# Interleaving of the next head group's row-maximum matmuls with the score and value matmuls in `attention_c`

A Trainium2 kernel in raw Bass, reviewed for correctness before it was run.

## The reference

~~~python
import numpy as np
import jax
import jax.numpy as jnp
def _softmax(x, axis=-1):
    return jax.nn.softmax(x, axis=axis)
def _gelu(x):
    return jax.nn.gelu(x, approximate=True)
def _silu(x):
    return jax.nn.silu(x)
def _sigmoid(x):
    return jax.nn.sigmoid(x)
def _layernorm(x, axis=-1, eps=1e-05):
    m = jnp.mean(x, axis=axis, keepdims=True)
    v = jnp.var(x, axis=axis, keepdims=True)
    return (x - m) / jnp.sqrt(v + eps)
def _scatter_add(tgt, idx, src, axis=0):
    return tgt.at[idx].add(src)
def _segment_sum(src, seg, n):
    return jax.ops.segment_sum(src, seg, n)
kernel_name = 'mk_xattn_ffn_d2_seqx_r4_27e445'
def setup_inputs(seed: int=0):
    np.random.seed(seed)
    _w = jnp.asarray
    def _rec_inputs():
        import jax
        import jax.numpy as jnp
        _rk = jax.random.key(seed)
        x = -0.0003929 + 0.9999 * jax.random.normal(jax.random.fold_in(_rk, 1), (4, 512, 256), jnp.float32)
        _lenS = 512 - jax.random.randint(jax.random.fold_in(_rk, 7), (4,), 0, max(1, 512 // 4) + 1, jnp.int32)
        _lenS2 = 1601 - jax.random.randint(jax.random.fold_in(_rk, 8), (4,), 0, max(1, 1601 // 4) + 1, jnp.int32)
        _ctx_1024P = jax.random.normal(jax.random.fold_in(_rk, 11), (4, 16, 256), jnp.float32)
        _ctx_1024c = jax.random.dirichlet(jax.random.fold_in(_rk, 511), 0.3 * jnp.ones((16,), jnp.float32), (4, 1601))
        _ctx_1024t = jnp.einsum('bsk,bkd->bsd', _ctx_1024c, _ctx_1024P)
        _ctx_1024t = _ctx_1024t * jax.lax.rsqrt(jnp.mean(jnp.square(_ctx_1024t)) + 1e-12) * 0.953939
        ctx_1024 = 2.81802e-05 + 1.00001 * (_ctx_1024t + 0.3 * jax.random.normal(jax.random.fold_in(_rk, 611), (4, 1601, 256), jnp.float32))
        _validS = jnp.arange(512)[None, :] < _lenS[:, None]
        _validS2 = jnp.arange(1601)[None, :] < _lenS2[:, None]
        _causal = jnp.tril(jnp.ones((512, 512), dtype=bool))
        mask_Bx1xSxS2_ik1 = jnp.where(jnp.broadcast_to(_validS2[:, None, None, :], (4, 1, 512, 1601)), 1, 0).astype(jnp.int32)
        return (x, ctx_1024, mask_Bx1xSxS2_ik1)
    x, ctx_1024, mask_Bx1xSxS2_ik1 = _rec_inputs()
    def _L0_xattn_setup():
        import jax, jax.numpy as jnp
        import numpy as np
        D_MODEL = 256
        key = jax.random.key(seed)
        ks = jax.random.split(key, 8)
        B, S, D = (8, 512, D_MODEL)
        scale = 1.0 / np.sqrt(D)
        return {'x1': jax.random.normal(ks[0], (B, S, D), dtype=jnp.float32), 'x2': jax.random.normal(ks[1], (B, S, D), dtype=jnp.float32), 'Wq': jax.random.normal(ks[2], (D, D), dtype=jnp.float32) * scale, 'bq': jnp.zeros((D,), dtype=jnp.float32), 'Wk': jax.random.normal(ks[3], (D, D), dtype=jnp.float32) * scale, 'bk': jnp.zeros((D,), dtype=jnp.float32), 'Wv': jax.random.normal(ks[4], (D, D), dtype=jnp.float32) * scale, 'bv': jnp.zeros((D,), dtype=jnp.float32)}
    _L0_xattn_all = _L0_xattn_setup()
    _L0_xattn_in = {k: v for k, v in _L0_xattn_all.items() if k in ('Wq', 'bq', 'Wk', 'bk', 'Wv', 'bv')}
    del _L0_xattn_all
    def _L0_ffn_setup():
        import jax, jax.numpy as jnp
        import numpy as np
        B, N, DIM = (2, 512, 256)
        HEADS, DIM_HEAD, EXPERTS = (8, 64, 8)
        SCALE = DIM_HEAD ** (-0.5)
        key = jax.random.key(seed)
        ks = jax.random.split(key, 6)
        dim_inner = HEADS * DIM_HEAD
        return {'x': jax.random.normal(ks[0], (B, N, DIM), jnp.float32), 'w_q': jax.random.normal(ks[1], (DIM, dim_inner), jnp.float32) * 0.02, 'w_k': jax.random.normal(ks[2], (DIM, dim_inner), jnp.float32) * 0.02, 'w_gate': jax.random.normal(ks[3], (DIM, HEADS * EXPERTS), jnp.float32) * 0.02, 'value_experts': jax.random.normal(ks[4], (EXPERTS, HEADS, DIM, DIM_HEAD), jnp.float32) * 0.02, 'output_experts': jax.random.normal(ks[5], (EXPERTS, HEADS, DIM_HEAD, DIM), jnp.float32) * 0.02}
    _L0_ffn_all = _L0_ffn_setup()
    _L0_ffn_in = {k: v for k, v in _L0_ffn_all.items() if k in ('w_q', 'w_k', 'w_gate', 'value_experts', 'output_experts')}
    del _L0_ffn_all
    def _L1_xattn_setup():
        import jax, jax.numpy as jnp
        import numpy as np
        EMBED = 256
        HEADS = 16
        HEAD_DIM = EMBED // HEADS
        B, S = (4, 512)
        key = jax.random.key(seed)
        ks = jax.random.split(key, 13)
        std = 1.0 / np.sqrt(EMBED)
        inp = {'q': jax.random.normal(ks[0], (B, S, EMBED), jnp.float32), 'k': jax.random.normal(ks[1], (B, S, EMBED), jnp.float32), 'v': jax.random.normal(ks[2], (B, S, EMBED), jnp.float32), 'mask': jax.random.randint(ks[3], (B, 1, S, S), 0, 2, jnp.int32), 'wq_w': jax.random.normal(ks[4], (EMBED, EMBED), jnp.float32) * std, 'wq_b': jax.random.normal(ks[5], (EMBED,), jnp.float32) * std, 'wk_w': jax.random.normal(ks[6], (EMBED, EMBED), jnp.float32) * std, 'wk_b': jax.random.normal(ks[7], (EMBED,), jnp.float32) * std, 'wv_w': jax.random.normal(ks[8], (EMBED, EMBED), jnp.float32) * std, 'wv_b': jax.random.normal(ks[9], (EMBED,), jnp.float32) * std, 'fo_w': jax.random.normal(ks[10], (EMBED, EMBED), jnp.float32) * std, 'fo_b': jax.random.normal(ks[11], (EMBED,), jnp.float32) * std}
        return inp
    _L1_xattn_all = _L1_xattn_setup()
    _L1_xattn_in = {k: v for k, v in _L1_xattn_all.items() if k in ('wq_w', 'wq_b', 'wk_w', 'wk_b', 'wv_w', 'wv_b', 'fo_w', 'fo_b')}
    del _L1_xattn_all
    def _L1_ffn_setup():
        import jax, jax.numpy as jnp
        import numpy as np
        TOP_K = 8
        NUM_EXPERTS = 32
        CAPACITY = 256
        key = jax.random.key(seed)
        k1, k2, k3, k4 = jax.random.split(key, 4)
        B, S, H, E, F = (2, 256, 256, NUM_EXPERTS, 192)
        return {'hidden_states': jax.random.normal(k1, (B, S, H), dtype=jnp.float32), 'gate_weight': jax.random.normal(k2, (E, H), dtype=jnp.float32) * 0.02, 'gate_up_proj': jax.random.normal(k3, (E, 2 * F, H), dtype=jnp.float32) * 0.02, 'down_proj': jax.random.normal(k4, (E, H, F), dtype=jnp.float32) * 0.02}
    _L1_ffn_all = _L1_ffn_setup()
    _L1_ffn_in = {k: v for k, v in _L1_ffn_all.items() if k in ('gate_weight', 'gate_up_proj', 'down_proj')}
    del _L1_ffn_all
    return {'x': x, 'ctx_1024': ctx_1024, 'mask_Bx1xSxS2_ik1': mask_Bx1xSxS2_ik1, 'L0_xattn_Wq': _L0_xattn_in['Wq'], 'L0_xattn_bq': _L0_xattn_in['bq'], 'L0_xattn_Wk': _L0_xattn_in['Wk'], 'L0_xattn_bk': _L0_xattn_in['bk'], 'L0_xattn_Wv': _L0_xattn_in['Wv'], 'L0_xattn_bv': _L0_xattn_in['bv'], 'L0_ffn_w_q': _L0_ffn_in['w_q'], 'L0_ffn_w_k': _L0_ffn_in['w_k'], 'L0_ffn_w_gate': _L0_ffn_in['w_gate'], 'L0_ffn_value_experts': _L0_ffn_in['value_experts'], 'L0_ffn_output_experts': _L0_ffn_in['output_experts'], 'L1_xattn_wq_w': _L1_xattn_in['wq_w'], 'L1_xattn_wq_b': _L1_xattn_in['wq_b'], 'L1_xattn_wk_w': _L1_xattn_in['wk_w'], 'L1_xattn_wk_b': _L1_xattn_in['wk_b'], 'L1_xattn_wv_w': _L1_xattn_in['wv_w'], 'L1_xattn_wv_b': _L1_xattn_in['wv_b'], 'L1_xattn_fo_w': _L1_xattn_in['fo_w'], 'L1_xattn_fo_b': _L1_xattn_in['fo_b'], 'L1_ffn_gate_weight': _L1_ffn_in['gate_weight'], 'L1_ffn_gate_up_proj': _L1_ffn_in['gate_up_proj'], 'L1_ffn_down_proj': _L1_ffn_in['down_proj']}
def reference(x, ctx_1024, mask_Bx1xSxS2_ik1, L0_xattn_Wq, L0_xattn_bq, L0_xattn_Wk, L0_xattn_bk, L0_xattn_Wv, L0_xattn_bv, L0_ffn_w_q, L0_ffn_w_k, L0_ffn_w_gate, L0_ffn_value_experts, L0_ffn_output_experts, L1_xattn_wq_w, L1_xattn_wq_b, L1_xattn_wk_w, L1_xattn_wk_b, L1_xattn_wv_w, L1_xattn_wv_b, L1_xattn_fo_w, L1_xattn_fo_b, L1_ffn_gate_weight, L1_ffn_gate_up_proj, L1_ffn_down_proj):
    import jax
    import jax.numpy as jnp
    def _L0_xattn_ref(x1, x2, Wq, bq, Wk, bk, Wv, bv):
        import jax, jax.numpy as jnp
        import numpy as np
        D_MODEL = 256
        q1 = jnp.einsum('bsd,de->bse', x1, Wq) + bq
        k2 = jnp.einsum('bsd,de->bse', x2, Wk) + bk
        v2 = jnp.einsum('bsd,de->bse', x2, Wv) + bv
        scale = 1.0 / np.sqrt(q1.shape[-1]).astype(np.float32)
        scores = jnp.einsum('bqd,bkd->bqk', q1, k2) * scale
        probs = jax.nn.softmax(scores, axis=-1)
        return jnp.einsum('bqk,bkd->bqd', probs, v2)
    def _L0_ffn_ref(x, w_q, w_k, w_gate, value_experts, output_experts):
        import jax, jax.numpy as jnp
        import numpy as np
        B, N, DIM = (2, 512, 256)
        HEADS, DIM_HEAD, EXPERTS = (8, 64, 8)
        SCALE = DIM_HEAD ** (-0.5)
        b, n, _ = x.shape
        q = (x @ w_q).reshape(b, n, HEADS, DIM_HEAD).transpose(0, 2, 1, 3)
        k = (x @ w_k).reshape(b, n, HEADS, DIM_HEAD).transpose(0, 2, 1, 3)
        gates = jax.nn.sigmoid((x @ w_gate).reshape(b, n, HEADS, EXPERTS).transpose(0, 2, 1, 3))
        sel = jnp.argmax(gates, axis=-1)
        gm = jax.nn.one_hot(sel, EXPERTS, dtype=x.dtype) * gates
        values = jnp.einsum('bhne,ehdk,bnd->bhnk', gm, value_experts, x)
        sim = jnp.einsum('bhid,bhjd->bhij', q * SCALE, k)
        causal_mask = jnp.triu(jnp.ones((n, n), dtype=bool), 1)
        sim = jnp.where(causal_mask, jnp.finfo(sim.dtype).min, sim)
        attn = jax.nn.softmax(sim, axis=-1)
        out = jnp.einsum('bhij,bhjk->bhik', attn, values)
        out = jnp.einsum('bhne,ehkd,bhnk->bhnd', gm, output_experts, out)
        return out.sum(axis=1)
    def _L1_xattn_ref(q, k, v, mask, wq_w, wq_b, wk_w, wk_b, wv_w, wv_b, fo_w, fo_b):
        import jax, jax.numpy as jnp
        import numpy as np
        EMBED = 256
        HEADS = 16
        HEAD_DIM = EMBED // HEADS
        B, S = (4, 512)
        N = q.shape[0]
        qp = (q @ wq_w.T + wq_b).reshape(N, -1, HEADS, HEAD_DIM)
        kp = (k @ wk_w.T + wk_b).reshape(N, -1, HEADS, HEAD_DIM)
        vp = (v @ wv_w.T + wv_b).reshape(N, -1, HEADS, HEAD_DIM)
        energy = jnp.einsum('nqhd,nkhd->nhqk', qp, kp)
        energy = jnp.where(mask == 0, jnp.float32(-1e+20), energy)
        attention = jax.nn.softmax(energy / np.float32(np.sqrt(EMBED)), axis=3)
        out = jnp.einsum('nhql,nlhd->nqhd', attention, vp).reshape(N, -1, EMBED)
        return out @ fo_w.T + fo_b
    def _L1_ffn_ref(hidden_states, gate_weight, gate_up_proj, down_proj):
        import jax, jax.numpy as jnp
        import numpy as np
        TOP_K = 8
        NUM_EXPERTS = 32
        CAPACITY = 256
        B, S, H = hidden_states.shape
        E = gate_weight.shape[0]
        N = B * S
        x = hidden_states.reshape(N, H)
        logits = x @ gate_weight.T
        probs = jax.nn.softmax(logits.astype(jnp.float32), axis=-1)
        topw, topi = jax.lax.top_k(probs, TOP_K)
        topw = topw / topw.sum(-1, keepdims=True)
        topw = topw.astype(x.dtype)
        flat_e = topi.reshape(-1)
        flat_w = topw.reshape(-1)
        flat_x = jnp.repeat(x, TOP_K, axis=0)
        oh = jax.nn.one_hot(flat_e, E, dtype=jnp.int32)
        pos = (jnp.cumsum(oh, axis=0) * oh).sum(-1) - 1
        buf = jnp.zeros((E, CAPACITY, H), x.dtype).at[flat_e, pos].set(flat_x, mode='drop')
        gu = jnp.einsum('ech,efh->ecf', buf, gate_up_proj)
        gate, up = jnp.split(gu, 2, axis=-1)
        h = jax.nn.silu(gate) * up
        eo = jnp.einsum('ecf,ehf->ech', h, down_proj)
        tok_out = eo.at[flat_e, pos].get(mode='fill', fill_value=0)
        out = (tok_out * flat_w[:, None]).reshape(N, TOP_K, H).sum(1)
        return out.reshape(B, S, H)
    x = x + _L0_xattn_ref(_layernorm(x, axis=-1), ctx_1024, L0_xattn_Wq, L0_xattn_bq, L0_xattn_Wk, L0_xattn_bk, L0_xattn_Wv, L0_xattn_bv)
    x = x + _L0_ffn_ref(_layernorm(x, axis=-1), L0_ffn_w_q, L0_ffn_w_k, L0_ffn_w_gate, L0_ffn_value_experts, L0_ffn_output_experts)
    x = x + _L1_xattn_ref(_layernorm(x, axis=-1), ctx_1024, ctx_1024, mask_Bx1xSxS2_ik1, L1_xattn_wq_w, L1_xattn_wq_b, L1_xattn_wk_w, L1_xattn_wk_b, L1_xattn_wv_w, L1_xattn_wv_b, L1_xattn_fo_w, L1_xattn_fo_b)
    x = x + _L1_ffn_ref(_layernorm(x, axis=-1), L1_ffn_gate_weight, L1_ffn_gate_up_proj, L1_ffn_down_proj)
    return x
_drawn_inputs = setup_inputs
def setup_inputs(seed=0):
    import zlib
    import numpy as np
    out = dict(_drawn_inputs(seed))
    spreads = {'L0_xattn_bq': (0.0, 0.507), 'L0_xattn_bk': (0.0, 0.8), 'L0_xattn_bv': (0.0, 0.1)}
    factors = {'L0_ffn_w_q': 8.0,
     'L0_ffn_w_k': 8.0,
     'L0_ffn_w_gate': 5.69,
     'L0_ffn_value_experts': 5.394,
     'L0_ffn_output_experts': 5.367,
     'L1_xattn_wq_b': 8.0,
     'L1_xattn_wk_b': 8.0,
     'L1_ffn_gate_weight': 8.0,
     'L1_ffn_gate_up_proj': 8.0,
     'L1_ffn_down_proj': 8.0}
    for name, (base, spread) in spreads.items():
        noise = np.random.default_rng([zlib.crc32(name.encode()), seed]).standard_normal(out[name].shape)
        drawn = base * np.exp(spread * noise) if base else spread * noise
        out[name] = jnp.asarray(drawn.astype(out[name].dtype))
    for name, factor in factors.items():
        out[name] = (out[name] * factor).astype(out[name].dtype)
    return out
~~~

## The kernel before

This version passed the check below.

Parts that the change does not touch are left out, as marked.

~~~python
from contextlib import ExitStack, contextmanager
import numpy as np
import concourse.bass as bass
from concourse import mybir
ALU = mybir.AluOpType
ACT = mybir.ActivationFunctionType
AX_X = mybir.AxisListType.X
F32 = mybir.dt.float32
BF16 = mybir.dt.bfloat16
I32 = mybir.dt.int32
P = 128
NB, S, D = 4, 512, 256
SK = 1601
NT = S // P
NC = D // P
NKT = -(-SK // P)
KW = [min(P, SK - P * i) for i in range(NKT)]
BANK = 512
NKC = -(-SK // BANK)
KC = [min(BANK, SK - BANK * i) for i in range(NKC)]
MC = [402, 400, 400, 399]
MO = [0, 402, 802, 1202]
EPS = 1e-5
SCALE_A = float(D) ** -0.5
HB, DB, EB = 8, 64, 8
SCALE_B = float(DB) ** -0.5
NJ = EB // 2
HC, DC = 16, 16
SCALE_C = float(D) ** -0.5
NG, GH = 4, 4
NS = 3
VW = 32
TERMS = [(0, 0), (0, 1), (0, 2), (1, 0), (1, 1), (2, 0)]
KROWS = len(TERMS) * DC
MASKED = -1e20
ED, KD = 32, 8
CAP, FD = 256, 192
NSLOT = ED * CAP
NTOK = NB * S
SPARE = S + NTOK
WEIGHT, TOKEN = D, D + ED
ROW = TOKEN + 1
NE = 6
NO = 4
AHEAD = 5
FIRST_WEIGHTS = 4
ZFILL = NSLOT // S
TWO_ONES = float(np.array(0x3F803F80, np.uint32).view(np.float32))
class Build:
# ... lines 50 to 52 left out
    def sb(self, ctx, name, shape, dt=F32):
        return ctx.enter_context(self.nc.sbuf_tensor(name, shape, dt))
    def sem(self, name):
        s = self.ctx.enter_context(self.nc.semaphore(name))
# ... lines 57 to 524 left out
def attention_b(k, A, b):
# ... lines 526 to 533 left out
    EARLY = HB * NT - 6
    SC = [(1, 384), (2, 0), (1, 0), (0, 0)]
    ORDER = [3, 1, 0, 2]
    DONE = [1, 2, 4, 4]
    OFF = [0, 512, 896, 1152]
    POFF = [0, P, 3 * P, 6 * P]
    with ExitStack() as own:
# ... lines 541 to 568 left out
        def _(pe):
# ... lines 570 to 611 left out
            def gates(h):
# ... lines 613 to 619 left out
                for j in range(NJ):
# ... lines 621 to 625 left out
                    pe.matmul(ps[:, 3 + j % 2, :], k.sel[:, j, :], gT[:, :], start=True, stop=True).then_inc(sel_mm, 1)
            def values(h):
                pe.wait_ge(ev_a, 2 * h + 2)
                pe.wait_ge(ev_v, 6 * h + 1)
# ... lines 630 to 662 left out
            for h in range(HB):
# ... lines 664 to 666 left out
                out(h - 1, 1)
                values(h)
                gates(h)
            for j in range(NJ):
# ... lines 671 to 796 left out
def context_c(k, A):
# ... lines 798 to 800 left out
    NST = NG + 2
# ... lines 802 to 837 left out
            for r in range(NB):
                for i in range(ZFILL // NB):
                    g.dma_start(parts[ZFILL // NB * r + i], k.xr[:, :, :].rearrange("p t d -> p (t d)")).then_inc(k.scattered, 16)
                g.wait_ge(v_ev, NKT * (r + 1))
                full = vf[:, r % 2, 0:NKT - 1, :]
                g.tensor_tensor(full, full, k.bvC[:, :].unsqueeze(1).to_broadcast([P, NKT - 1, D]), ALU.add).then_inc(v_full, 1)
                g.wait_ge(v_full, r + 1)
                tail = vf[0:KW[-1], r % 2, NKT - 1, :]
                g.tensor_tensor(tail, tail, k.bvC[0:KW[-1], :], ALU.add).then_inc(v_tail, 1)
                g.wait_ge(v_tail, r + 1)
        @block.tensor
        def _(pe):
            for r in range(NB):
                pe.wait_ge(ld_ctxT[r % 2], 16 * (r // 2 + 1))
                for m in range(NC):
                    for i in range(NKC):
                        if r + m:
                            pe.wait_ge(k_ev, NKC * (NC * r + m - 1) + i + 1)
                        for c in range(NC):
                            mm = pe.matmul(ps[:, i, 0:KC[i]], k.wkC[:, c, m * P:(m + 1) * P],
                                           ctxT[:, r % 2, c, i * BANK:i * BANK + KC[i]], start=c == 0, stop=c == NC - 1)
                        mm.then_inc(k_mm, 1)
                for i in range(NKT):
                    n = NKT * r + i
                    if n >= 4:
                        pe.wait_ge(v_ev, n - 3)
                    for c in range(NC):
                        mm = pe.matmul(ps[0:KW[i], 4 + n % 4, 0:D], ctxT[:, r % 2, c, i * P:i * P + KW[i]], k.wvC[:, c, :],
                                       start=c == 0, stop=c == NC - 1)
                    mm.then_inc(v_mm, 1)
        @block.scalar
        def _(act):
            for r in range(NB):
                for m in range(NC):
                    if r:
                        act.wait_ge(split_k, 4 * (NC * (r - 1) + m + 1) - 2)
                    for i in range(NKC):
                        act.wait_ge(k_mm, NKC * (NC * r + m) + i + 1)
                        nc.scalar.activation(kf[:, m, i * BANK:i * BANK + KC[i]], ps[:, i, 0:KC[i]], ACT.Identity,
                                             bias=k.bkC[:, m:m + 1]).then_inc(k_ev, 1)
                if r >= 2:
                    act.wait_ge(stored[r % 2], 16 * NST * (r // 2))
                for i in range(NKT):
                    n = NKT * r + i
                    act.wait_ge(v_mm, n + 1)
                    nc.scalar.copy(vf[0:KW[i], r % 2, i, :], ps[0:KW[i], 4 + n % 4, 0:D]).then_inc(v_ev, 1)
        @block.vector
        def _(v):
            at = 0
            for r in range(NB):
                if r >= 2:
                    v.wait_ge(stored[r % 2], 16 * NST * (r // 2))
                for m in range(NC):
                    v.wait_ge(k_ev, NKC * (NC * r + m + 1))
                    if at >= 8:
                        v.wait_ge(split_k, at - 4)
                    at = split3(v, split_k, at, kf[:, m, :], [k3[:, r % 2, i, m, :] for i in range(3)], rest[:, m % 2, :])
def attention_c(k, A, b):
    nc, ps = k.nc, k.ps
    n = NormSems(k, "nc")
    ld_maskN = [k.sem(f"c_ld_maskN{i}") for i in range(2)]
    ld_maskT = [k.sem(f"c_ld_maskT{i}") for i in range(2)]
    stored = [k.sem(f"c_stored{i}") for i in range(NC)]
    (ld_v, v_ev, q_mm, q_ev, split_q, biasN, biasT, tail) = (
        k.sem("c_" + x) for x in ("ld_v", "v_ev", "q_mm", "q_ev", "split_q", "biasN", "biasT", "tail"))
    ld_k = [k.sem(f"d_ld_k{i}") for i in range(NS)]
    ld_q = [k.sem(f"d_ld_q{i}") for i in range(NS)]
    (ld_m, mx_mm, mx_v, neg, split_m, m_turned, m_row, s_mm, exped, pv_mm, acc_ev, acc_turned, o_rec,
     o_nat, o_turned, oT_a, oT_v, f_mm, f_ev, xb_done, ones) = (
        k.sem("d_" + x) for x in (
            "ld_m", "mx_mm", "mx_v", "neg", "split_m", "m_turned", "m_row", "s_mm", "exp", "pv_mm",
            "acc_ev", "acc_turned", "o_rec", "o_nat", "o_turned", "oT_a", "oT_v", "f_mm", "f_ev", "xb", "ones"))
    NU = NT * GH * NKC
    def banks(g):
        return (5, 6, 0, 1) if g == 0 else (5, 6)
    with ExitStack() as own:
        kS = k.sb(own, "kS", [P, NS, GH, SK + SK % 2], BF16)
        qS = k.sb(own, "qS", [P, NS, GH, S], BF16)
        mp = k.sb(own, "d_mp", [P, NT, GH, NKC])
        m1 = k.sb(own, "d_m1", [P, 2, NT * GH])
        m3 = k.sb(own, "d_m3", [P, NT, 3, GH], BF16)
        mrow = k.sb(own, "d_mrow", [3 * GH, S], BF16)
        prob = k.sb(own, "d_prob", [P, 2, GH, S])
        acc = k.sb(own, "d_acc", [P, S])
        rec = k.sb(own, "d_rec", [P, NT, GH])
        oN = k.sb(own, "d_oN", [P, NT, D])
        oT = k.sb(own, "d_oT", [P, NC, S])
        xb = k.sb(own, "d_xb", [P, NT, D])
        maskN = k.sb(own, "maskN", [P, NT, SK], BF16)
        maskT = k.sb(own, "maskT", [P, NKT, S], BF16)
        vaug = k.sb(own, "vaug", [P, NKT, HC, VW])
        q3 = k.sb(own, "c_q3", [P, 3, NC, S], BF16)
        rawN = k.sb(own, "c_rawN", [P, 2, SK], I32)
        rawT = k.sb(own, "c_rawT", [P, 2, 2, S], I32)
        qf, rest = oT, oN[:, :, :].rearrange("p t d -> p (t d)").rearrange("p (c s) -> p c s", c=NC)
        vf = prob[:, :, :, :].rearrange("p a h s -> p (a h s)")[:, 0:NKT * D].rearrange("p (t d) -> p t d", d=D)
        block = own.enter_context(nc.Block())
        pairs = [(i, min(2, NKT - i)) for i in range(0, NKT, 2)]
        def load_q(eng, g):
            r = 0
            for w in (3, 2, 1):
                eng.dma_start(qS[r * DC:(r + w) * DC, g % NS, :, :], k.q_parts[g, 0:w].rearrange(
                    "j (d h) s -> (j d) h s", h=GH)).then_inc(ld_q[g % NS], 16)
                r += w
        @block.sync
        def _(sp):
            def load_k(g):
                r = 0
                for i, w in ((0, 3), (1, 2), (2, 1)):
                    for j in range(w):
                        sp.dma_start(kS[(r + j) * DC:(r + j + 1) * DC, g % NS, :, 0:SK], k.k_parts[bass.ds(b, 1), g, i].rearrange(
                            "a (d h) s -> d (a h) s", h=GH)).then_inc(ld_k[g % NS], 16)
                    r += w
            def load_maskN(t):
                sp.dma_start(rawN[:, t % 2, :], A["mask"][bass.ds(b, 1), t * P:(t + 1) * P].rearrange(
                    "a p s -> p (a s)")).then_inc(ld_maskN[t % 2], 16)
            load_maskN(0)
            load_k(0)
            sp.wait_ge(ld_q[0], 48)
            load_maskN(1)
            sp.wait_ge(biasN, 1)
            load_maskN(2)
            sp.dma_start(vf[:, 0:NKT - 1, :], k.v_all[bass.ds(b, 1), :, 0:NKT - 1, :].rearrange("a p t d -> p (a t) d")).then_inc(ld_v, 16)
            sp.dma_start(vf[0:KW[-1], NKT - 1, :], k.v_all[bass.ds(b, 1), 0:KW[-1], NKT - 1, :].rearrange("a p d -> p (a d)")).then_inc(ld_v, 16)
            for j, (i, w) in enumerate(pairs):
                if j == 2:
                    sp.wait_ge(biasN, 2)
                    load_maskN(3)
                if j == 3:
                    load_k(1)
                    load_q(sp, 1)
                if j >= 2:
                    sp.wait_ge(biasT, j - 1)
                rows = KW[i + w - 1]
                sp.dma_start(rawT[0:rows, j % 2, 0:w, :], A["maskT"][bass.ds(b, 1), i * P:i * P + (w - 1) * P + rows].rearrange(
                    "a (w p) s -> p (a w) s", w=w)).then_inc(ld_maskT[j % 2], 16)
            for g in range(NG):
                sp.wait_ge(m_row, g + 1)
                for i in range(3):
                    sp.dma_start(qS[KROWS + i:KROWS + i + 1, g % NS, :, :],
                                 mrow[i * GH:(i + 1) * GH, :]).then_inc(ld_m, 16)
                if g == 0:
                    sp.wait_ge(stored[1], 32)
                    load_k(2)
                    load_q(sp, 2)
                elif g + NS - 1 < NG:
                    sp.wait_ge(s_mm, 2 * NKT * g)
                    load_k(g + NS - 1)
                    load_q(sp, g + NS - 1)
        @block.gpsimd
        def _(g):
            norm_gpsimd(g, n)
            for i in range(NS):
                g.memset(kS[KROWS:KROWS + 3, i, :, :].rearrange("p h s -> p (h s)").bitcast(F32), TWO_ONES).then_inc(ones, 1)
            g.wait_ge(ones, NS)
            g.tensor_tensor(xb[:, :, :], k.x[:, :, :], k.boC[:, :].unsqueeze(1).to_broadcast([P, NT, D]),
                            ALU.add).then_inc(xb_done, 1)
            g.memset(vaug[:, :, :, DC:DC + 1], 1.0).then_inc(tail, 1)
            g.memset(vaug[:, :, :, DC + 1:VW], 0.0).then_inc(tail, 1)
            for j, (i, w) in enumerate(pairs):
                g.wait_ge(ld_maskT[j % 2], 16 * (j // 2 + 1))
                g.tensor_scalar(maskT[0:KW[i], i:i + w, :], rawT[0:KW[i], j % 2, 0:w, :], 0.0, MASKED, ALU.is_equal,
                                ALU.mult).then_inc(biasT, 1)
        @block.tensor
        def _(pe):
            def maxima(g, u):
                t, h, i = u // (GH * NKC), u // NKC % GH, u % NKC
                n = NU * g + u
                if u == 0:
                    pe.wait_ge(ld_q[g % NS], 16 * 3 * (g // NS + 1))
                    pe.wait_ge(ld_k[g % NS], 16 * len(TERMS) * (g // NS + 1))
                if n >= len(banks(g)):
                    pe.wait_ge(mx_v, n - len(banks(g)) + 1)
                pe.matmul(ps[:, banks(g)[n % len(banks(g))], 0:MC[i]], qS[0:KROWS, g % NS, h, t * P:(t + 1) * P],
                          kS[0:KROWS, g % NS, h, MO[i]:MO[i] + MC[i]], start=True, stop=True).then_inc(mx_mm, 1)
            def turn_maxima(g):
                pe.wait_ge(split_m, 4 * (g + 1))
                if g >= 2:
                    pe.wait_ge(o_nat, g - 1)
                for t in range(NT):
                    mm = pe.transpose(ps[0:3 * GH, 7, 0:BANK // 2].bitcast(BF16)[:, t * P:(t + 1) * P],
                                      m3[:, t, :, :].rearrange("p a h -> p (a h)"), k.identb[:, :])
                mm.then_inc(m_turned, 1)
            def scores(g, i, a, between):
                w = KW[i]
                if g == 0 and a == 0 and i % 2 == 0:
                    pe.wait_ge(biasT, i // 2 + 1)
                if i == 0 and a == 0:
                    pe.wait_ge(ld_m, 48 * (g + 1))
                    pe.wait_ge(ones, min(g + 1, NS))
                if g + i >= 1:
                    pe.wait_ge(exped, 2 * (NKT * g + i) - 1 + a)
                for j in range(2):
                    h = 2 * a + j
                    pe.matmul(ps[0:w, h, :], k.identb[0:w, 0:w], maskT[0:w, i, :], start=True, stop=False)
                    mm = pe.matmul(ps[0:w, h, :], kS[0:KROWS + 3, g % NS, h, i * P:i * P + w],
                                   qS[0:KROWS + 3, g % NS, h, :], start=False, stop=True)
                    if j:
                        mm.then_inc(s_mm, 1)
                    between()
            def values(g, i, between):
                w = KW[i]
                pe.wait_ge(exped, 2 * (NKT * g + i) + 2)
                if g == 0 and i == 0:
                    pe.wait_ge(tail, 2)
                    pe.wait_ge(v_ev, 2)
                if g >= 1 and i == 0:
                    pe.wait_ge(acc_ev, g)
                for h in range(GH):
                    mm = pe.matmul(ps[VW * h:VW * (h + 1), 4, :], vaug[0:w, i, GH * g + h, :],
                                   prob[0:w, i % 2, h, :], start=i == 0, stop=i == NKT - 1)
                    if h in (0, 2):
                        between()
                mm.then_inc(pv_mm, 1)
            def turn_out(g):
                pe.wait_ge(acc_ev, g + 1)
                pe.wait_ge(m_row, min(g + 2, NG))
                if g >= 1:
                    pe.wait_ge(o_nat, g)
                for t in range(NT):
                    mm = pe.transpose(ps[:, 7, t * P:(t + 1) * P], acc[:, t * P:(t + 1) * P], k.ident[:, :])
                mm.then_inc(acc_turned, 1)
            norm_tensor(pe, k, n, k.xn)
            turned_wait(pe, n)
            for m in range(NC):
                for c in range(NC):
                    mm = pe.matmul(ps[:, 2 + m, :], k.wqC[:, c, m * P:(m + 1) * P], k.xT[:, c, :],
                                   start=c == 0, stop=c == NC - 1)
                mm.then_inc(q_mm, 1)
            for u in range(NU):
                maxima(0, u)
            turn_maxima(0)
            for g in range(NG):
                chunks = iter(range(NU if g + 1 < NG else 0))
                def maximum():
                    u = next(chunks, None)
                    if u is not None:
                        maxima(g + 1, u)
                for i in range(NKT):
                    if i == NKT - 1 and g + 1 < NG:
                        turn_maxima(g + 1)
                    scores(g, i, 0, maximum)
                    scores(g, i, 1, maximum)
                    if i == 1 and g >= 1:
                        turn_out(g - 1)
                    if i >= 1:
                        values(g, i - 1, maximum)
                values(g, NKT - 1, maximum)
            turn_out(NG - 1)
            for t in range(NT):
                if t == 0:
                    pe.wait_ge(exped, 2 * NKT * NG)
                    pe.wait_ge(o_nat, NG)
                for c in range(NC):
                    mm = pe.transpose(ps[:, c, t * P:(t + 1) * P], oN[:, t, c * P:(c + 1) * P], k.ident[:, :])
            mm.then_inc(o_turned, 1)
            pe.wait_ge(oT_a, 1)
            pe.wait_ge(oT_v, 1)
            for t in range(NT):
                if t >= 2:
                    pe.wait_ge(f_ev, t - 1)
                for c in range(NC):
                    mm = pe.matmul(ps[:, 2 + t % 2, 0:D], oT[:, c, t * P:(t + 1) * P], k.woC[:, c, :],
                                   start=c == 0, stop=c == NC - 1)
                mm.then_inc(f_mm, 1)
        @block.scalar
        def _(act):
            turned_scalar(act, k, n, k.xT)
            for m in range(NC):
                act.wait_ge(q_mm, m + 1)
                nc.scalar.activation(qf[:, m, :], ps[:, 2 + m, :], ACT.Identity,
                                     bias=k.bqC[:, m:m + 1]).then_inc(q_ev, 1)
            for m in range(NC):
                act.wait_ge(split_q, 4 * (m + 1))
                for a in range(2):
                    act.dma_start(k.q_parts[2 * m + a].rearrange("i p s -> p i s"),
                                  q3[a * GH * DC:(a + 1) * GH * DC, :, m, :]).then_inc(stored[m], 16)
                act.wait_ge(stored[m], 32)
                if m == 0:
                    load_q(act, 0)
            act.wait_ge(ld_v, 32)
            act.wait_ge(tail, 2)
            nc.scalar.copy(vaug[:, 0:NKT - 1, :, 0:DC], vf[:, 0:NKT - 1, :].rearrange("p t (h d) -> p t h d", d=DC)).then_inc(v_ev, 1)
            nc.scalar.copy(vaug[0:KW[-1], NKT - 1, :, 0:DC], vf[0:KW[-1], NKT - 1, :].rearrange("p (h d) -> p h d", d=DC)).then_inc(v_ev, 1)
            act.wait_ge(v_ev, 2)
            for g in range(NG):
                for i in range(NKT):
                    w = KW[i]
                    for a in range(2):
                        act.wait_ge(s_mm, 2 * (NKT * g + i) + a + 1)
                        if NKT * g + i >= 2:
                            act.wait_ge(pv_mm, NKT * g + i - 1)
                        nc.scalar.activation(prob[0:w, i % 2, 2 * a:2 * a + 2, :], ps[0:w, 2 * a:2 * a + 2, :],
                                             ACT.Exp, scale=SCALE_C).then_inc(exped, 1)
                act.wait_ge(pv_mm, NKT * (g + 1))
                if g >= 1:
                    act.wait_ge(acc_turned, g)
                nc.scalar.copy(acc[:, :], ps[:, 4, :]).then_inc(acc_ev, 1)
            act.wait_ge(o_turned, 1)
            nc.scalar.copy(oT[:, 0, :], ps[:, 0, :]).then_inc(oT_a, 1)
        @block.vector
        def _(v):
            def maxima(g):
                for u in range(NU):
                    if u == 8 and g >= 2:
                        outputs(g - 2)
                    if g == 0 and u % (GH * NKC) == 0:
                        if u:
                            bias(u // (GH * NKC))
                        v.wait_ge(biasN, u // (GH * NKC) + 1)
                    t, h, i = u // (GH * NKC), u // NKC % GH, u % NKC
                    n = NU * g + u
                    v.wait_ge(mx_mm, n + 1)
                    bank = ps[:, banks(g)[n % len(banks(g))], 0:MC[i]]
                    v.tensor_tensor_reduce(bank, bank, maskN[:, t, MO[i]:MO[i] + MC[i]], 1.0, -3.0e38,
                                           ALU.add, ALU.max, mp[:, t, h, i:i + 1]).then_inc(mx_v, 1)
                v.wait_ge(mx_v, NU * (g + 1))
                if g >= 1:
                    v.wait_ge(split_m, 4 * g)
                v.tensor_reduce(m1[:, 0, :], mp[:, :, :, :].rearrange("p t h i -> p (t h) i"), AX_X, ALU.max,
                                negate=True).then_inc(neg, 1)
                v.wait_ge(neg, g + 1)
                if g >= 1:
                    v.wait_ge(m_turned, g)
                f = [m1[:, i, :].rearrange("p (t h) -> p t h", t=NT) for i in range(2)]
                split3(v, split_m, 4 * g, f[0], [m3[:, :, i, :] for i in range(3)], f[1])
                v.wait_ge(m_turned, g + 1)
                if g >= 1:
                    v.wait_ge(ld_m, 48 * g)
                v.tensor_copy(mrow[:, :], ps[0:3 * GH, 7, 0:BANK // 2].bitcast(BF16)).then_inc(m_row, 1)
            def outputs(g):
                v.wait_ge(acc_turned, g + 1)
                o = ps[:, 7, :].rearrange("p (t h c) -> p t h c", t=NT, h=GH)
                v.reciprocal(rec[:, :, :], o[:, :, :, DC]).then_inc(o_rec, 1)
                v.wait_ge(o_rec, g + 1)
                v.tensor_tensor(oN[:, :, GH * DC * g:GH * DC * (g + 1)].rearrange("p t (h c) -> p t h c", h=GH),
                                o[:, :, :, 0:DC], rec[:, :, :].unsqueeze(3).to_broadcast([P, NT, GH, DC]),
                                ALU.mult).then_inc(o_nat, 1)
            norm_vector(v, n, k.x, k.xn)
            turned_vector(v, k, n, k.xT)
            def bias(t):
                v.wait_ge(ld_maskN[t % 2], 16 * (t // 2 + 1))
                v.tensor_scalar(maskN[:, t, :], rawN[:, t % 2, :], 0.0, MASKED, ALU.is_equal,
                                ALU.mult).then_inc(biasN, 1)
            bias(0)
            for m in range(NC):
                v.wait_ge(q_ev, m + 1)
                split3(v, split_q, 4 * m, qf[:, m, :], [q3[:, i, m, :] for i in range(3)], rest[:, m, :])
            v.wait_ge(split_q, 4 * NC)
            maxima(0)
            for g in range(NG):
                if g + 1 < NG:
                    maxima(g + 1)
            outputs(NG - 2)
            outputs(NG - 1)
            v.wait_ge(o_turned, 1)
            v.tensor_copy(oT[:, 1, :], ps[:, 1, :]).then_inc(oT_v, 1)
            v.wait_ge(xb_done, 1)
            for t in range(NT):
                v.wait_ge(f_mm, t + 1)
                v.tensor_tensor(k.xr[:, t, 0:D], ps[:, 2 + t % 2, 0:D], xb[:, t, :], ALU.add).then_inc(f_ev, 1)
def route_last(k, slots):
    with ExitStack() as own:
        r = Route(k, own, "r")
        block = own.enter_context(k.nc.Block())
        @block.sync
        def _(sp):
            r.keep(sp, NB)
            sp.wait_ge(r.kept, 16)
        @block.tensor
        def _(pe):
            r.turn(pe)
            r.logits(pe)
            r.counts(pe)
        @block.scalar
        def _(act):
            turned_scalar(act, k, r.n, r.xT, bank=6)
            r.exponentials(act)
        @block.gpsimd
        def _(g):
            norm_gpsimd(g, r.n)
            r.tokens(g)
        @block.vector
        def _(v):
            statistics(v, r.n, r.x)
            r.normalise(v)
            turned_vector(v, k, r.n, r.xT, bank=6)
            r.shift(v)
            r.choose(v)
            r.places(v)
            v.wait_ge(r.placed, 2)
            v.wait_ge(slots.step, find_slots(v, k, slots))
def experts(k, A, out):
    nc, ps = k.nc, k.ps
    ld = [k.sem(f"e_ld{i}") for i in range(NE)]
    (turned, bT_ev, g_mm, u_mm, silu, h_done, d_mm, o_ev, copied, padded) = (
        k.sem("e_" + x) for x in ("turned", "bT_ev", "g_mm", "u_mm", "silu", "h", "d_mm", "o_ev", "copied", "padded"))
    F2 = FD - P
    with ExitStack() as own:
        up = k.sb(own, "e_up", [P, NE, NC, 2 * FD])
        down = k.sb(own, "e_down", [P, NE, 2, D])
        buf = k.sb(own, "e_buf", [P, NE, 2, ROW])
        bT = k.sb(own, "e_bT", [P, 2, NC, CAP])
        sg = k.sb(own, "e_sg", [P, 2, 2, CAP])
        hT = k.sb(own, "e_hT", [P, 2, 2, CAP])
        o = k.sb(own, "e_o", [P, NO, 2, D])
        block = own.enter_context(nc.Block())
        @block.gpsimd
        def _(g):
            for i in range(AHEAD):
                scatter_rows(g, k, [i], k.last[i])
            for e in range(ED):
                if e + AHEAD < KD:
                    scatter_rows(g, k, [e + AHEAD], k.last[e + AHEAD])
                g.wait_ge(o_ev, 2 * (e + 1))
                if e >= 1:
                    g.wait_ge(k.added, 32 * e)
                for s in range(2):
                    g.indirect_dma_start(out=k.total[:, :], out_offset=bass.IndirectOffsetOnAxis(
                        ap=buf[:, e % NE, s, TOKEN:ROW].bitcast(I32), axis=0), in_=o[:, e % NO, s, :], in_offset=None,
                        bounds_check=SPARE + CAP - 1, oob_is_err=True, compute_op=ALU.add).then_inc(k.added, 16)
        @block.sync
        def _(sp):
            for e in range(ED):
                if e >= NE:
                    sp.wait_ge(d_mm, e - NE + 1)
                    sp.wait_ge(k.added, 32 * (e - NE + 1))
                i = e % NE
                sp.dma_start(up[:, i], A["D_up"][e]).then_inc(ld[i], 16)
                sp.dma_start(down[:, i, 0], A["D_down"][e, 0:P]).then_inc(ld[i], 16)
                sp.dma_start(down[0:F2, i, 1], A["D_down"][e, P:FD]).then_inc(ld[i], 16)
                if e == 0:
                    sp.wait_ge(k.scattered, 16 * (ZFILL + 1) + 16 * NT * KD * NB)
                if e < KD:
                    sp.wait_ge(k.last[e], 16 * NT)
                sp.dma_start(buf[:, i], k.table[e * CAP:(e + 1) * CAP].rearrange("(p s) d -> p s d", p=P)).then_inc(ld[i], 16)
            sp.wait_ge(k.added, 32 * ED)
            sp.dma_start(out.rearrange("b s d -> (b s) d"), k.total[S:SPARE, :]).then_inc(copied, 16)
            sp.wait_ge(copied, 16)
        @block.tensor
        def _(pe):
            def turn(e):
                pe.wait_ge(ld[e % NE], 64 * (e // NE + 1))
                if e >= 2:
                    pe.wait_ge(bT_ev, e - 1)
                for c in range(NC):
                    for s in range(2):
                        mm = pe.transpose(ps[:, e % 2, c * CAP + s * P:c * CAP + (s + 1) * P],
# ... lines 1286 to 1346 left out
class Row(Build):
    def __init__(self, nc, ctx):
# ... lines 1349 to 1351 left out
        def dram(name, shape, dt):
            return nc.dram_tensor(name, shape, dt, kind="Internal").ap()
        self.ps = ctx.enter_context(nc.psum_tensor("ps", [P, 8, BANK], F32))
# ... lines 1355 to 1386 left out
        self.scattered = ctx.enter_context(nc.semaphore("scattered"))
        self.last = [ctx.enter_context(nc.semaphore(f"last{i}")) for i in range(KD)]
        self.loaded = ctx.enter_context(nc.semaphore("loaded"))
        self.added = ctx.enter_context(nc.semaphore("added"))
# ... lines 1391 to 1422 left out
def layouts(i):
# ... lines 1424 to 1427 left out
    T = lambda x: _np.asarray(x).T
# ... lines 1429 to 1447 left out
def kernel(**inputs):
# ... lines 1449 to 1452 left out
    for name, a in layouts(inputs).items():
        arrays[f"in_{name}"] = a
        A[name] = nc.dram_tensor(f"in_{name}", a.shape, mybir.dt.from_np(a.dtype), kind="ExternalInput").ap()
    out = nc.dram_tensor("out_0", (NB, S, D), F32, kind="ExternalOutput").ap()
# ... lines 1457 to 1460 left out
~~~

## The change

In `attention_c` the tensor engine fills gaps in group `g`'s score and value work with row-maximum matmuls for group `g + 1`. The change keeps the four value matmuls of a key tile together by removing the `between` callback from `values`. One `maximum()` call per key tile, placed after the value matmuls, takes over the filling. The arithmetic and the semaphores stay as they were.

~~~diff
--- before.py
+++ after.py
@@ -1034,9 +1034,9 @@
                                    qS[0:KROWS + 3, g % NS, h, :], start=False, stop=True)
                     if j:
                         mm.then_inc(s_mm, 1)
                     between()
-            def values(g, i, between):
+            def values(g, i):
                 w = KW[i]
                 pe.wait_ge(exped, 2 * (NKT * g + i) + 2)
                 if g == 0 and i == 0:
                     pe.wait_ge(tail, 2)
@@ -1045,10 +1045,8 @@
                     pe.wait_ge(acc_ev, g)
                 for h in range(GH):
                     mm = pe.matmul(ps[VW * h:VW * (h + 1), 4, :], vaug[0:w, i, GH * g + h, :],
                                    prob[0:w, i % 2, h, :], start=i == 0, stop=i == NKT - 1)
-                    if h in (0, 2):
-                        between()
                 mm.then_inc(pv_mm, 1)
             def turn_out(g):
                 pe.wait_ge(acc_ev, g + 1)
                 pe.wait_ge(m_row, min(g + 2, NG))
@@ -1080,10 +1078,11 @@
                     scores(g, i, 1, maximum)
                     if i == 1 and g >= 1:
                         turn_out(g - 1)
                     if i >= 1:
-                        values(g, i - 1, maximum)
-                values(g, NKT - 1, maximum)
+                        values(g, i - 1)
+                    maximum()
+                values(g, NKT - 1)
             turn_out(NG - 1)
             for t in range(NT):
                 if t == 0:
                     pe.wait_ge(exped, 2 * NKT * NG)
~~~

## The check

The check is the build for the chip, then a run in the instruction-level simulator with its race detector on. The run must end, and the outputs must be finite and agree with the reference within bounds. The ways it can end:

A. it passes
B. a data race: two accesses to the same memory (SBUF, PSUM or DRAM) that nothing orders, a PSUM bank conflict among them
C. a semaphore race: a wait that different increments can meet, or an increment or clear that is not ordered with a wait and can change what the wait sees
D. deadlock or hang: instructions wait on each other for ever, whether the build finds the cycle, the simulator stops, or the run times out
E. NaN or inf turns up in an output or on the way
F. wrong values: finite, but they differ from the reference by more than the check allows
G. a read of memory that was never written or still holds another tile's data, or an access out of bounds
H. the build refuses the kernel: no space, an operand or instruction that the hardware rules do not allow, or a check of the builder such as low-precision accumulation
I. the chip stops the program with an error

## The review, before the run

**Count of interleaved maxima (highest risk).** The change alters how many `maximum()` calls happen per key tile, so the supply has to be counted against the point where all of them must be out.

- `NKC = ceil(1601/512) = 4` and `NU = NT * GH * NKC = 4*4*4 = 64` chunks per group. `NKT = ceil(1601/128) = 13`.
- `scores` calls `between()` inside `for j in range(2)`, so it issues two chunks per call and four per key tile.
- Before the change, `values` issued two more (`if h in (0, 2)`). By the top of `i = 12`, 12*4 + 11*2 = 70 calls had been made, so all 64 chunks were out.
- After the change, each tile gives 4 + 1 = 5 calls. By the top of `i = 12` that is 12*5 = 60, so chunks 60 to 63 are not out.

The deadline is `if i == NKT - 1 and g + 1 < NG: turn_maxima(g + 1)`, which stands before that tile's `scores`. `turn_maxima` opens with `pe.wait_ge(split_m, 4 * (g + 1))`, so the first such call, for group 1, needs `split_m >= 8`.

`split_m` is raised only by the vector engine's `split3(v, split_m, 4 * g, ...)`, four per group. In `maxima(1)` that call comes after all 64 trips of `v.wait_ge(mx_mm, n + 1)` and after `v.wait_ge(mx_v, NU * (g + 1))`.

At trip `u = 60`, `n = 124` and the vector engine waits for `mx_mm >= 125`. The tensor engine has issued 64 + 60 = 124 maxima, so `mx_mm` stays at 124. The 125th would come from `scores(0, 12, 0, maximum)`, which stands behind the blocked `split_m` wait.

The tensor engine therefore waits for `split_m` 8 while it stands at 4, and the vector engine waits for `mx_mm` 125 while it stands at 124. The Trainium skill's "Trainium Architecture — The Big Picture" says each engine runs its own instruction stream and meets the others only through semaphores. No later matmul on the tensor engine can be issued past this wait.

The total over the group would be 65 calls, which covers 64. The fault is in position, not in the total. No other code supplies the missing chunks: `maxima(0, u)` is a separate full loop, and `chunks` for group 1 is drained only by `maximum()`.

**Other engines at that moment.** Scalar finishes the exponentials of tile 11 and then waits on `s_mm` for tile 12. Sync waits on `m_row` 2, which follows the vector engine's copy. Gpsimd has no work that raises `mx_mm` or `split_m`. Nothing breaks the cycle.

**PSUM banks.** Maxima of later groups use banks 5 and 6, guarded by `pe.wait_ge(mx_v, n - len(banks(g)) + 1)`. Scores use banks 0 to 3 and wait on `exped`. Values use bank 4 and wait on `acc_ev` at a group's start. Bank 7 is held by `o_nat` and `m_row`. Moving the calls changes none of these guards, and the four-bank to two-bank switch happens after `split_m` 4, when group 0 is fully read.

**Buffer reuse.** `prob[:, i % 2]` is guarded by `pv_mm` (scalar) and `exped` (tensor). The increment still sits on the last value matmul, so counts are unchanged. `kS` and `qS` slots are reloaded on `s_mm`, also unchanged. Group 2's slot load waits on `m_row` 1 and `stored[1]`, both reached.

**Accumulation.** Value matmuls keep `start=i == 0, stop=i == NKT - 1` in separate 32-partition quadrants. Removing the maxima between them does not affect the sums.

**Shapes, numerics, build rules.** Both `values` call sites match the new signature. No operand changes.

The place that deserves least trust is `turn_maxima(g + 1)` at `i == NKT - 1`, against five chunks per tile.

A 2%, B 1%, C 0.5%, D 95%, E 0.3%, F 0.5%, G 0.3%, H 0.3%, I 0.1%.

Forecast: D

## The result

The version deadlocked.

~~~text
DeadlockException: Deadlock detected!
simulate(): machine quiescent with 21 timeline(s) still parked — deadlock:
  core 0 I-3096: parked on SemWait { wait: SyncWait { sync_type: semaphore, id: 125, ant_name: Some("d_m_row"), wait_mode: sem_ge_imm, wait_value: Some(2), wait_reg: None }, receive_overhead_ns: 0 }
  core 0 I-3614: parked on DeviceAcquire { device: Engine { engine: PE, component: WAIT_STAGE }, role: OTHER, parts: DeviceParts { mask: 65535, mode: 0 } }
  core 0 I-3614: parked on SemWait { wait: SyncWait { sync_type: semaphore, id: 127, ant_name: Some("d_split_m"), wait_mode: sem_ge_imm, wait_value: Some(8), wait_reg: None }, receive_overhead_ns: 29 }
  core 0 I-3615: parked on DeviceAcquire { device: Engine { engine: PE, component: WAIT_STAGE }, role: OTHER, parts: DeviceParts { mask: 65535, mode: 0 } }
  core 0 I-3616: parked on DeviceAcquire { device: Engine { engine: PE, component: WAIT_STAGE }, role: OTHER, parts: DeviceParts { mask: 65535, mode: 0 } }
  core 0 I-3617: parked on DeviceAcquire { device: Engine { engine: PE, component: WAIT_STAGE }, role: OTHER, parts: DeviceParts { mask: 65535, mode: 0 } }
  core 0 I-3619: parked on DeviceAcquire { device: Engine { engine: PE, component: WAIT_STAGE }, role: OTHER, parts: DeviceParts { mask: 65535, mode: 0 } }
  core 0 I-4655: parked on SemWait { wait: SyncWait { sync_type: semaphore, id: 124, ant_name: Some("d_s_mm"), wait_mode: sem_ge_imm, wait_value: Some(25), wait_reg: None }, receive_overhead_ns: 4 }
  core 0 I-5218: parked on SemWait { wait: SyncWait { sync_type: semaphore, id: 113, ant_name: Some("d_mx_mm"), wait_mode: sem_ge_imm, wait_value: Some(125), wait_reg: None }, receive_overhead_ns: 7 }
  core 0 I-5220: parked on DeviceAcquire { device: Engine { engine: DVE, component: WAIT_STAGE }, role: OTHER, parts: DeviceParts { mask: 65535, mode: 0 } }
  core 0 I-5222: parked on DeviceAcquire { device: Engine { engine: DVE, component: WAIT_STAGE }, role: OTHER, parts: DeviceParts { mask: 65535, mode: 0 } }
  core 0 I-5224: parked on DeviceAcquire { device: Engine { engine: DVE, component: WAIT_STAGE }, role: OTHER, parts: DeviceParts { mask: 65535, mode: 0 } }
  core 0 I-5226: parked on DeviceAcquire { device: Engine { engine: DVE, component: WAIT_STAGE }, role: OTHER, parts: DeviceParts { mask: 65535, mode: 0 } }
  core 0 I-5567: parked on SemWait { wait: SyncWait { sync_type: semaphore, id: 96, ant_name: Some("barrier_Pool_Activation_PE_DVE_SP_gather"), wait_mode: sem_ge_imm, wait_value: Some(4), wait_reg: None }, receive_overhead_ns: 8 }
[cut]
~~~

## The repair

A later version passed the same check. Against the failing version:

~~~diff
--- before.py
+++ after.py
@@ -1075,18 +1075,20 @@
                     if i == NKT - 1 and g + 1 < NG:
                         turn_maxima(g + 1)
                     scores(g, i, 0, maximum)
                     scores(g, i, 1, maximum)
                     if i == 1 and g >= 1:
                         turn_out(g - 1)
                     if i >= 1:
                         values(g, i - 1)
                     maximum()
+                    if i % 3 == 1:
+                        maximum()
                 values(g, NKT - 1)
             turn_out(NG - 1)
             for t in range(NT):
                 if t == 0:
                     pe.wait_ge(exped, 2 * NKT * NG)
                     pe.wait_ge(o_nat, NG)
                 for c in range(NC):
                     mm = pe.transpose(ps[:, c, t * P:(t + 1) * P], oN[:, t, c * P:(c + 1) * P], k.ident[:, :])
             mm.then_inc(o_turned, 1)
~~~

## Why

The change lowers the rate at which `attention_c` issues the next group's maxima. The point by which all of them must be out stays where it was.

**The arithmetic.** `NU = NT * GH * NKC` is 4 * 4 * 4 = 64 chunks per group, and `NKT` is 13.

- **Per `scores` call.** `between()` runs once per trip of `for j in range(2)`, so a call issues two chunks and a key tile issues four.
- **Before the change.** `values` added two more through `if h in (0, 2)`. At the top of trip `i = 12` of group 0, 12*4 + 11*2 = 70 calls had been made, so all 64 chunks were out.
- **After the change.** Each tile makes 4 + 1 = 5 calls, so 60 chunks are out at that point. Chunks 60 to 63 are still to come.

**The cycle.** On the tensor engine, `turn_maxima(g + 1)` under `if i == NKT - 1` comes first in trip 12. `scores(g, i, 0, maximum)`, which would issue chunk 60, comes after it. `turn_maxima(1)` begins with `pe.wait_ge(split_m, 4 * (g + 1))`, which needs 8.

On the vector engine, `maxima(1)` runs its loop of 64 trips first. The `split3(v, split_m, 4 * g, ...)` that takes `split_m` from 4 to 8 comes after that loop. Trip `u = 60` waits for `mx_mm` to reach 64 + 60 + 1 = 125, and only 64 + 60 = 124 maxima were issued.

So the tensor engine waits for a split behind the vector loop, and the vector loop waits for a matmul behind the tensor engine's wait.

**The tool's lines.** They carry these numbers: `d_split_m` parked at 8 and `d_mx_mm` parked at 125. The wait on `d_s_mm` for 25 is the scalar engine at `2 * (NKT * g + i) + a + 1` with `g = 0`, `i = 12`, `a = 0`. Twelve tiles had raised it to 24. The wait on `d_m_row` for 2 is the sync engine in its trip `g = 1`. Both are consequences. The `barrier_..._gather` wait is no part of the cycle counted here.

**The repair.** `if i % 3 == 1: maximum()` adds a call at tiles 1, 4, 7 and 10, four calls before trip 12. That makes 60 + 4 = 64, exactly `NU`, so `turn_maxima` finds every chunk issued. This removes the cycle; no wait was loosened or dropped. There is no spare chunk. Calls beyond 64 find the iterator empty and issue nothing.

The extra call at tile 1 stands after `turn_out(g - 1)`. That keeps clear of a second limit: in groups 2 and later, the vector engine's `outputs(g - 2)` at `u == 8` needs the transposes of `turn_out`.

The new signature `values(g, i)` and the grouping of the value matmuls are not wrong in themselves: what failed is that two calls per key tile left `values` and one came back. The repair keeps both.

**Not settled.** Nothing shown tells whether the repaired order is faster than the original. A smaller or larger number of extra calls was not run.

## On a chip

Yes, it would hang a chip too, since each engine would wait on a semaphore whose increment stands behind the other's wait. This rests on the code's order of waits and on the skill's architecture page, by which each engine runs its own instruction stream and synchronises only through semaphores; it was not run on a chip.

## The review in hindsight

The review was right, and the step that decided it was counting calls up to a position instead of over the whole group: "By the top of `i = 12` that is 12*5 = 60, so chunks 60 to 63 are not out." It then noted that 65 calls in all do cover 64, which is the check that would have let the fault through.

It set the waits side by side with values, "the tensor engine therefore waits for `split_m` 8" and "the vector engine waits for `mx_mm` 125". The tool printed both. Its reading of the scalar and sync engines, parked on `s_mm` for tile 12 and on `m_row` 2, also matches the printed waits of 25 and 2. No real flaw shows in it against this result.

## What to carry to other kernels

When work for a later stage is spread as filler through a loop, count the pieces issued before the first instruction that needs them all, not the total over the loop. Here 65 calls covered 64 chunks, but only 60 came before the wait. Removing or moving a callback can change that count even when no semaphore line is touched. A repair that meets the count exactly, as this one does with 64 of 64, should be counted again whenever a tile count or a chunk count changes.
